# A change to a kernel

A Trainium2 kernel in Tile for eight cores. Each change is traced through the code before it is run; then its result is given, and at the end why.

## The inputs

From the reference program:

~~~python
kernel_name = 'mk_vit_tower_d1_tok_img1024_r4_f1b3a9'
~~~

The reference program's inputs, by name, type and shape, before any split over the cores:

~~~text
x: bfloat16 [32, 3, 96, 96]
L0_tok_W: bfloat16 [256, 768]
L0_tok_b: bfloat16 [256]
L0_tok_class_token: bfloat16 [1, 1, 256]
L0_tok_pos_embedding: bfloat16 [1, 37, 256]
L0_attn_ln1_w: bfloat16 [256]
L0_attn_ln1_b: bfloat16 [256]
L0_attn_q_w: bfloat16 [256, 256]
L0_attn_q_b: bfloat16 [256]
L0_attn_k_w: bfloat16 [256, 256]
L0_attn_k_b: bfloat16 [256]
L0_attn_v_w: bfloat16 [256, 256]
L0_attn_v_b: bfloat16 [256]
L0_attn_o_w: bfloat16 [256, 256]
L0_attn_o_b: bfloat16 [256]
L0_attn_ln2_w: bfloat16 [256]
L0_attn_ln2_b: bfloat16 [256]
L0_attn_fc_w: bfloat16 [1024, 256]
L0_attn_fc_b: bfloat16 [1024]
L0_attn_proj_w: bfloat16 [256, 1024]
L0_attn_proj_b: bfloat16 [256]
L0_ffn_gate_w: bfloat16 [16, 256]
L0_ffn_Wg: bfloat16 [16, 1024, 256]
L0_ffn_Wu: bfloat16 [16, 1024, 256]
L0_ffn_Wd: bfloat16 [16, 256, 1024]
L0_ffn_Sg: bfloat16 [512, 256]
L0_ffn_Su: bfloat16 [512, 256]
L0_ffn_Sd: bfloat16 [256, 512]
~~~

## The kernel

This version passes the check below.

~~~python
from concourse import mybir
import concourse.bass as bass
BF = mybir.dt.bfloat16
F32 = mybir.dt.float32
I32 = mybir.dt.int32
ALU = mybir.AluOpType
AF = mybir.ActivationFunctionType
ET = mybir.EngineType
AX = mybir.AxisListType.X
EPS = 1e-5
ALL = [list(range(8))]
LNEXP = "natural_log_exp_and_others"
GELU = "gelu_and_others"
def input_shard_spec():
    r = ("core_a", "core_b", "hbm")
    return {
        "x": (r, None, None, None),
        "L0_ffn_Wg": (r, None, None),
        "L0_ffn_Wu": (r, None, None),
        "L0_ffn_Wd": (r, None, None),
    }
def kernel(tc, ins, outs):
    nc = tc.nc
    with tc.sbuf_pool(name="sb", bufs=1) as sb, tc.psum_pool(name="ps", bufs=1) as ps:
        with tc.manual_schedule(engines={ET.PE, ET.Activation, ET.DVE}):
            body(tc, nc, sb, ps, ins, outs)
def body(tc, nc, sb, ps, ins, outs):
    V, A, G, T = nc.vector, nc.scalar, nc.gpsimd, nc.tensor
    def ap(n):
        h = ins[n]
        return h[tuple(slice(None) for _ in h.shape)]
    def t(shape, dt, name):
        return sb.tile(shape, dt, name=name)
    cnt = [0]
    cur = []
    def open_m(name, bufs):
        cm = tc.psum_pool(name=name, bufs=1)
        cur[:] = [cm, cm.__enter__(), bufs]
    def close_m():
        cur[0].__exit__(None, None, None)
    def pm(name):
        cnt[0] += 1
        return cur[1].tile([128, 512], F32, name=f"{name}{cnt[0]}", tag="m", bufs=cur[2])
    open_m("ma", 5)
    def ptw():
        cnt[0] += 1
        return ps.tile([128, 1024], BF, name=f"tw{cnt[0]}", tag="tw", bufs=1)
    def pw():
        cnt[0] += 1
        return ps.tile([128, 1024], BF, name=f"w{cnt[0]}", tag="w", bufs=2)
    def mm(out, lhsT, rhs, start, stop):
        return T.matmul(out, lhsT=lhsT, rhs=rhs, start=start, stop=stop, skip_group_check=True)
    def act(out, in_, func, **kw):
        return A.activation(out=out, in_=in_, func=func, **kw)
    A.preload_act_table_set(LNEXP)
    wz = t([128, 512], BF, "wz")
    V.memset(wz[:], 0.0)
    def warm(n, tag="tw", bufs=None):
        cnt[0] += 1
        d = ps.tile([128, 512], F32, name=f"warm{cnt[0]}", tag=tag, bufs=1 if tag == "tw" else 2)
        for _ in range(n):
            mm(d[:], wz[:, 0:128], wz[:], True, True)
    def keep(z, n):
        for _ in range(n):
            mm(z[:], wz[:, 0:128], wz[:], False, False)
    idt = t([128, 128], BF, "idt")
    G.memset(idt[:], 0.0)
    G.affine_select(out=idt[:], in_=idt[:], pattern=[[-1, 128]], compare_op=ALU.not_equal, fill=1.0, base=0, channel_multiplier=1)
    psel = t([96, 6, 2, 32], BF, "psel")
    G.memset(psel[:], 0.0)
    for half in range(2):
        v = psel[:, :, half, half:32:2]
        G.affine_select(out=v, in_=v, pattern=[[-16, 6], [-1, 16]], compare_op=ALU.not_equal, fill=1.0, base=0, channel_multiplier=1)
    Pm = t([39, 148], BF, "Pm")
    G.memset(Pm[:], 0.0)
    G.affine_select(out=Pm[:, 0:144], in_=Pm[:, 0:144], pattern=[[0, 4], [-1, 36]], compare_op=ALU.not_equal, fill=1.0, base=-1, channel_multiplier=1)
    G.affine_select(out=Pm[:, 0:144], in_=Pm[:, 0:144], pattern=[[0, 144]], compare_op=ALU.not_equal, fill=1.0, base=-37, channel_multiplier=1)
    G.affine_select(out=Pm[:, 144:148], in_=Pm[:, 144:148], pattern=[[0, 4]], compare_op=ALU.not_equal, fill=1.0, base=0, channel_multiplier=1)
    G.affine_select(out=Pm[:, 144:148], in_=Pm[:, 144:148], pattern=[[0, 4]], compare_op=ALU.not_equal, fill=1.0, base=-38, channel_multiplier=1)
    ones1 = t([1, 160], BF, "ones1")
    V.memset(ones1[:], 1.0)
    epst = t([128, 2], F32, "epst")
    V.memset(epst[:, 0:1], EPS)
    V.memset(epst[:, 1:2], EPS * EPS)
    def nat(name):
        return sb.tile([128, 4096], BF, name=name, tag=name[:3], bufs=1)
    xr = t([96, 12, 96], BF, "xr")
    nc.sync.dma_start(out=xr[:], in_=ap("x").rearrange("b c h w -> h (b c) w"))
    Wn = t([128, 2, 768], BF, "Wn")
    nc.sync.dma_start(out=Wn[:], in_=ap("L0_tok_W").rearrange("(h d) k -> d h k", h=2))
    ld = lambda out, in_: nc.sync.dma_start(out=out, in_=in_)
    posb = t([39, 256], BF, "posb")
    ld(posb[0:37, :], ap("L0_tok_pos_embedding")[0])
    ld(posb[37:38, :], ap("L0_tok_b").unsqueeze(0))
    ld(posb[38:39, :], ap("L0_tok_class_token")[0])
    qkvn = t([128, 3, 2, 256], BF, "qkvn")
    bqkv = t([1, 768], BF, "bqkv")
    for i, n in enumerate("qkv"):
        ld(qkvn[:, i], ap(f"L0_attn_{n}_w").rearrange("(h d) k -> d h k", h=2))
    for i, n in enumerate("qkv"):
        ld(bqkv[0:1, i * 256:i * 256 + 256], ap(f"L0_attn_{n}_b").unsqueeze(0))
    lnv = t([8, 128], BF, "lnv")
    for i, n in enumerate(["ln1_w", "ln1_b", "ln2_w", "ln2_b"]):
        ld(lnv[2 * i:2 * i + 2, :], ap("L0_attn_" + n).rearrange("(h d) -> h d", h=2))
    on = t([128, 2, 256], BF, "on")
    ld(on[:], ap("L0_attn_o_w").rearrange("(h d) k -> d h k", h=2))
    fcn = t([128, 8, 256], BF, "fcn")
    ld(fcn[:], ap("L0_attn_fc_w").rearrange("(c d) k -> d c k", d=128))
    pjn = t([128, 2, 1024], BF, "pjn")
    ld(pjn[:], ap("L0_attn_proj_w").rearrange("(h d) k -> d h k", h=2))
    ob = t([1, 256], BF, "ob")
    ld(ob[:], ap("L0_attn_o_b").unsqueeze(0))
    fcb = t([1, 1024], BF, "fcb")
    ld(fcb[:], ap("L0_attn_fc_b").unsqueeze(0))
    pjb = t([1, 256], BF, "pjb")
    ld(pjb[:], ap("L0_attn_proj_b").unsqueeze(0))
    gan = t([16, 256], BF, "gan")
    ld(gan[:], ap("L0_ffn_gate_w"))
    Wgt, Wut = nat("Wgn"), nat("Wun")
    Wgn = Wgt[:].rearrange("p (e c k) -> p e c k", e=2, c=8)
    Wun = Wut[:].rearrange("p (e c k) -> p e c k", e=2, c=8)
    Wdn = t([128, 2, 2, 1024], BF, "Wdn")
    Sgn = t([128, 4, 256], BF, "Sgn")
    Sun = t([128, 4, 256], BF, "Sun")
    Sdn = t([128, 2, 512], BF, "Sdn")
    for e in range(2):
        nc.sync.dma_start(out=Wgn[:, e], in_=ap("L0_ffn_Wg")[e].rearrange("(c d) k -> d c k", d=128))
        nc.sync.dma_start(out=Wun[:, e], in_=ap("L0_ffn_Wu")[e].rearrange("(c d) k -> d c k", d=128))
    nc.sync.dma_start(out=Sgn[:], in_=ap("L0_ffn_Sg").rearrange("(c d) k -> d c k", d=128))
    nc.sync.dma_start(out=Sun[:], in_=ap("L0_ffn_Su").rearrange("(c d) k -> d c k", d=128))
    nc.sync.dma_start(out=Sdn[:], in_=ap("L0_ffn_Sd").rearrange("(h d) k -> d h k", h=2))
    for e in range(2):
        nc.sync.dma_start(out=Wdn[:, e], in_=ap("L0_ffn_Wd")[e].rearrange("(h d) k -> d h k", h=2))
    units = []
    def evac(i, out, in_):
        if i % 2 == 0:
            V.tensor_copy(out=out, in_=in_)
        else:
            A.copy(out=out, in_=in_)
    def queue(dst, blocks):
        for k in range(0, len(blocks), 4):
            units.append((dst, k * 128, blocks[k:k + 4]))
    def pmb():
        cnt[0] += 1
        return cur[1].tile([128, 1024], BF, name=f"mw{cnt[0]}", tag="m", bufs=cur[2])
    def bg_pe(n=2, pool=pw):
        pt = pool()
        todo = [units.pop(0) for _ in range(n)]
        for j, src in enumerate(b for u in todo for b in u[2]):
            T.transpose(pt[:, j * 128:j * 128 + 128], src, idt[:])
        return pt, todo
    def bg_ev(eng, work):
        pt, todo = work
        assert all(u[0] is todo[0][0] for u in todo)
        k, n = todo[0][1], 512 * len(todo)
        evac(eng, todo[0][0][:, k:k + n], pt[:, 0:n])
    def bg(eng, n=2):
        bg_ev(eng, bg_pe(n))
    woT = t([128, 2, 256], BF, "woT")
    fcT = t([128, 8, 2, 128], BF, "fcT")
    pjT = t([128, 8, 256], BF, "pjT")
    WgT = t([128, 2, 8, 2, 128], BF, "WgT")
    WuT = t([128, 2, 8, 2, 128], BF, "WuT")
    WdT = t([128, 2, 8, 256], BF, "WdT")
    SgT = t([128, 4, 2, 128], BF, "SgT")
    SuT = t([128, 4, 2, 128], BF, "SuT")
    SdT = t([128, 4, 256], BF, "SdT")
    queue(fcT[:].rearrange("p c k n -> p (c k n)"), [fcn[:, c, kh * 128:kh * 128 + 128] for c in range(8) for kh in range(2)])
    queue(woT[:].rearrange("p k n -> p (k n)"), [on[:, dh, kh * 128:kh * 128 + 128] for kh in range(2) for dh in range(2)])
    queue(pjT[:].rearrange("p c d -> p (c d)"), [pjn[:, dh, c * 128:c * 128 + 128] for c in range(8) for dh in range(2)])
    for e in range(2):
        for dst, src in ((WgT, Wgn), (WuT, Wun)):
            queue(dst[:, e].rearrange("p c k n -> p (c k n)"), [src[:, e, c, kh * 128:kh * 128 + 128] for c in range(8) for kh in range(2)])
    queue(SgT[:].rearrange("p c k n -> p (c k n)"), [Sgn[:, c, kh * 128:kh * 128 + 128] for c in range(4) for kh in range(2)])
    queue(SuT[:].rearrange("p c k n -> p (c k n)"), [Sun[:, c, kh * 128:kh * 128 + 128] for c in range(4) for kh in range(2)])
    queue(SdT[:].rearrange("p c d -> p (c d)"), [Sdn[:, dh, c * 128:c * 128 + 128] for c in range(4) for dh in range(2)])
    for e in range(2):
        queue(WdT[:, e].rearrange("p c d -> p (c d)"), [Wdn[:, e, dh, c * 128:c * 128 + 128] for c in range(8) for dh in range(2)])
    warm(8)
    xs = t([96, 8, 148], BF, "xs")
    Wr = t([128, 2, 8, 96], BF, "Wr")
    xps = [pm("xp")[0:96, 0:192] for _ in range(5)] + [ps.tile([128, 512], F32, name="xp5", tag="w", bufs=2)[0:96, 0:192]]
    xsv = xs[:, :, 0:144].rearrange("p q (b gh g) -> p gh b g q", b=4, gh=6)
    for gh in range(6):
        for half in range(2):
            for c in range(3):
                mm(xps[gh][32 * c:32 * c + 32, :].rearrange("p (b g q) -> p b g q", b=4, g=6), psel[:, gh, half],
                   xr[:].rearrange("h (b c) (g hf q) -> h c hf b g q", c=3, hf=2, q=8)[:, c, half], half == 0, half == 1)
        evac(gh, xsv[:, gh], xps[gh].rearrange("p (b g q) -> p b g q", b=4, g=6))
    warm(2)
    V.tensor_copy(out=Wr[:, 0], in_=Wn[:, 0].rearrange("d (p q) -> d q p", q=8))
    A.copy(out=Wr[:, 1], in_=Wn[:, 1].rearrange("d (p q) -> d q p", q=8))
    WT = t([96, 8, 256], BF, "WT")
    wts = [pw(), pw()] + [cur[1].tile([128, 1024], BF, name=f"wt{i}", tag="m", bufs=5) for i in range(2)]
    for k in range(4):
        for j in range(4):
            q, h = k * 2 + j // 2, j % 2
            T.transpose(wts[k][0:96, j * 128:(j + 1) * 128], Wr[:, h, q], idt[:])
        evac(k, WT[:, k * 2:k * 2 + 2].rearrange("p q d -> p (q d)"), wts[k][0:96, 0:512])
    wt4 = cur[1].tile([128, 1024], BF, name="wt4", tag="m", bufs=5)
    h0p = [pm("h0")[0:74, 0:256] for _ in range(2)]
    for g in range(2):
        mm(h0p[g], Pm[:, g * 74:g * 74 + 74], posb[:], True, False)
        n = 74 if g == 0 else 70
        for q in range(8):
            mm(h0p[g][0:n], xs[:, q, g * 74:g * 74 + n], WT[:, q], False, q == 7)
    wqkv = t([128, 2, 768], BF, "wqkv")
    wtl = []
    for i in range(3):
        pt = pw() if i < 2 else wt4
        wtl.append(pt)
        for kh in range(2):
            for dh in range(2):
                T.transpose(pt[:, kh * 256 + dh * 128:kh * 256 + dh * 128 + 128], qkvn[:, i, dh, kh * 128:kh * 128 + 128], idt[:])
    zA, zB = pm("zA"), pm("zB")
    pt = ptw()
    T.transpose(pt[:, 0:8], lnv[:], idt[0:8, 0:8])
    mm(zA[:], ones1[:, 0:128], bqkv[:, 0:512], True, False)
    for j in range(4):
        mm(zB[32 * j:32 * j + 32, :], ones1[:, 128:160], bqkv[:, 256:768], True, False)
    def stats(src, name):
        st = t([74, 2, 6], F32, name + "st")
        mv = t([74, 2, 2], F32, name + "mv")
        return st, mv
    def stat(src, st, mv, g):
        V.bn_stats(out=st[:, g], in_=src[g] if isinstance(src, list) else src[:, g])
        V.bn_aggr(out=mv[:, g], in_=st[:, g])
    lt = t([74, 2], F32, "lt")
    def rstd(mv, r, g, scale=1.0, bias=0):
        act(lt[:, g:g + 1], mv[:, g, 1:2], AF.Ln, scale=scale, bias=epst[0:74, bias:bias + 1])
        return act(r[:, g:g + 1], lt[:, g:g + 1], AF.Exp, scale=-0.5)
    def add_ln(x, a, b, st, mv, r):
        for g in range(2):
            V.tensor_tensor(out=x[:, g], in0=a[:, g], in1=b[g], op=ALU.add)
        for g in range(2):
            V.bn_stats(out=st[:, g], in_=x[:, g])
        for g in range(2):
            V.bn_aggr(out=mv[:, g], in_=st[:, g])
        act(lt[:], mv[:, :, 1], AF.Ln, scale=1.0, bias=epst[0:74, 0:1])
        act(r[:], lt[:], AF.Exp, scale=-0.5)
    st1, mv1 = stats(h0p, "l1")
    r1, r1x = t([74, 2], F32, "r1"), t([74, 2], F32, "r1x")
    xn = t([74, 2, 256], BF, "xn")
    h0 = t([74, 2, 256], F32, "h0")
    x1 = t([74, 2, 256], F32, "x1")
    for g in range(2):
        stat(h0p, st1, mv1, g)
        rstd(mv1, r1, g, 1.0 + EPS, 1)
    lnT = t([128, 8], F32, "lnT")
    V.tensor_copy(out=lnT[:], in_=pt[:, 0:8])
    def wq(i, eng):
        evac(eng, wqkv[:, :, i * 256:i * 256 + 256], wtl[i][:, 0:512].rearrange("p (k d) -> p k d", k=2))
    for g in range(2):
        V.tensor_scalar(out=xn[:, g], in0=h0p[g], scalar1=mv1[:, g, 0:1], scalar2=r1[:, g:g + 1], op0=ALU.subtract, op1=ALU.mult)
    wq(2, 1)
    wq(0, 1)
    wq(1, 1)
    keep(zA, 2)
    def featmajor(src, dst, wi, vonly=False):
        pt = ptw()
        for g in range(2):
            for kh in range(2):
                T.transpose(pt[:, kh * 148 + g * 74:kh * 148 + g * 74 + 74], src[:, g, kh * 128:kh * 128 + 128], idt[0:74, 0:74])
        for kh in range(2):
            s = pt[:, kh * 148:kh * 148 + 148]
            d = dst[:, kh, 0:148]
            if wi is None:
                if kh == 0:
                    V.tensor_copy(out=dst[:, :, 0:148], in_=pt[:, 0:296].rearrange("p (k n) -> p k n", k=2))
            elif kh == 0 or vonly:
                V.tensor_scalar(out=d, in0=s, scalar1=lnT[:, wi + kh:wi + kh + 1], scalar2=lnT[:, wi + 2 + kh:wi + 3 + kh], op0=ALU.mult, op1=ALU.add)
            else:
                act(d, s, AF.Identity, scale=lnT[:, wi + 1:wi + 2], bias=lnT[:, wi + 3:wi + 4])
    xnT = t([128, 2, 160], BF, "xnT")
    G.memset(xnT[:, :, 148:160], 0.0)
    featmajor(xn, xnT, 0, True)
    zV = pm("zV")
    mm(zV[:, 0:256], ones1[:, 0:128], bqkv[:, 512:768], True, False)
    for j in range(4):
        mm(zV[32 * j:32 * j + 32, 256:320], ones1[:, 128:160], bqkv[:, 64 * j:64 * j + 64], False, False)
    bg(1)
    for kh in range(2):
        mm(zA[:], xnT[:, kh, 0:128], wqkv[:, kh, 0:512], False, kh == 1)
    for kh in range(2):
        for j in range(4):
            mm(zB[32 * j:32 * j + 32, :], xnT[:, kh, 128:160], wqkv[:, kh, 256:768], False, kh == 1)
    for kh in range(2):
        mm(zV[:, 0:256], xnT[:, kh, 0:128], wqkv[:, kh, 512:768], False, kh == 1)
    for kh in range(2):
        for j in range(4):
            mm(zV[32 * j:32 * j + 32, 256:320], xnT[:, kh, 128:160], wqkv[:, kh, 64 * j:64 * j + 64], False, kh == 1)
    def phi_exp(z, n, name):
        e = t([128, n], BF, name + "e")
        act(e[:], z, AF.Exp)
        return e
    def phi_min(e):
        V.tensor_scalar(out=e[:], in0=e[:], scalar1=1.0, scalar2=None, op0=ALU.min)
    def phi(z, e, n, name):
        r = t([128, n], BF, name)
        V.scalar_tensor_tensor(out=r[:], in0=z, scalar=1.0, in1=e[:], op0=ALU.add, op1=ALU.max)
        return r
    vA = t([128, 17, 16], BF, "vA")
    vB = t([128, 17, 16], BF, "vB")
    G.memset(vA[:, 16, :], 1.0)
    G.memset(vB[:, 16, :], 1.0)
    eA = phi_exp(zA[:], 512, "qkA")
    ekB = phi_exp(zB[:, 0:256], 256, "kB")
    eqB = phi_exp(zV[:, 256:320], 64, "qB")
    A.copy(out=vA[:, 0:16, :], in_=zV[:, 0:256].rearrange("p (h e) -> p e h", h=16))
    A.copy(out=vB[:, 0:16, :], in_=zB[:, 256:512].rearrange("p (h e) -> p e h", h=16))
    bg(1)
    for g in range(2):
        A.copy(out=h0[:, g], in_=h0p[g])
    w1 = bg_pe(1)
    w2 = bg_pe(2, ptw)
    phi_min(eA)
    phi_min(ekB)
    qkA = phi(zA[:], eA, 512, "qkA")
    phi_min(eqB)
    jobs = [(qkA[:, 64 * c:64 * c + 64], qkA[:, 256:512], vA, V) for c in range(4)]
    prs, p2s, Sbs = {}, {}, {}
    def prod1(n):
        q, k, v, E = jobs[n]
        pr = sb.tile([128, 4, 16, 16], BF, name=f"pr{n}", tag="pr", bufs=5)
        E.tensor_tensor(out=pr[:], in0=q.rearrange("p (h d) -> p h d", h=4).unsqueeze(2).to_broadcast([128, 4, 16, 16]),
                        in1=k.rearrange("p (h d) -> p h d", h=16).unsqueeze(1).to_broadcast([128, 4, 16, 16]), op=ALU.mult)
        prs[n] = pr
    def sum1(n, S):
        for d in range(16):
            mm(S, idt[:], prs[n][:].rearrange("p h g d -> p (h g) d")[:, :, d], d == 0, d == 15)
        Sb = t([128, 4, 16], BF, f"Sb{n}")
        A.copy(out=Sb[:].rearrange("p h g -> p (h g)"), in_=S)
        Sbs[n] = Sb
    def prod2(n):
        q, k, v, E = jobs[n]
        p2 = sb.tile([128, 4, 17, 16], BF, name=f"p2{n}", tag="p2", bufs=5)
        E.tensor_tensor(out=p2[:], in0=Sbs[n][:].unsqueeze(2).to_broadcast([128, 4, 17, 16]),
                        in1=v[:].unsqueeze(1).to_broadcast([128, 4, 17, 16]), op=ALU.mult)
        p2s[n] = p2
    atA = t([128, 256], BF, "atA")
    atB = t([128, 64], BF, "atB")
    NDs = []
    def sum2(n):
        ND = pm("ND")
        NDs.append(ND)
        for d in range(16):
            mm(ND[:, 0:68], idt[:], p2s[n][:].rearrange("p h e g -> p (h e) g")[:, :, d], d == 0, d == 15)
    def norm(n):
        ndv = NDs[n][:, 0:68].rearrange("p (h e) -> p h e", e=17)
        rc = t([128, 4], F32, f"rc{n}")
        V.reciprocal(out=rc[:], in_=ndv[:, :, 16])
        at = atA[:, 64 * n:64 * n + 64] if n < 4 else atB[:]
        V.tensor_tensor(out=at.rearrange("p (h e) -> p h e", e=16), in0=ndv[:, :, 0:16], in1=rc[:].unsqueeze(2).to_broadcast([128, 4, 16]), op=ALU.mult)
    prod1(0)
    kB = phi(zB[:, 0:256], ekB, 256, "kB")
    qB = phi(zV[:, 256:320], eqB, 64, "qB")
    jobs.append((qB[:], kB[:], vB, G))
    prod1(4)
    sum1(0, pm("S")[:, 0:64])
    bg_ev(1, w1)
    bg(1)
    prod1(1)
    prod1(2)
    sum1(1, pm("S")[:, 0:64])
    for g in range(2):
        rstd(mv1, r1x, g)
    prod2(0)
    prod1(3)
    sum1(2, pm("S")[:, 0:64])
    w3 = bg_pe()
    prod2(1)
    sum1(4, pm("S")[:, 0:64])
    prod2(4)
    bg_ev(1, w2)
    bg_ev(1, w3)
    for g in range(2):
        G.tensor_scalar(out=x1[:, g], in0=h0[:, g], scalar1=mv1[:, g, 0:1], scalar2=r1x[:, g:g + 1], op0=ALU.subtract, op1=ALU.mult)
    sum1(3, pm("S")[:, 0:64])
    prod2(2)
    prod2(3)
    sum2(0)
    bg(1)
    norm(0)
    sum2(1)
    norm(1)
    bg(1)
    sum2(2)
    norm(2)
    sum2(3)
    norm(3)
    sum2(4)
    norm(4)
    aT = t([128, 2, 148], BF, "aT")
    pt = ptw()
    for kh in range(2):
        T.transpose(pt[:, kh * 128:kh * 128 + 128], atA[:, kh * 128:kh * 128 + 128], idt[:])
    T.transpose(pt[0:64, 256:384], atB[:], idt[:])
    T.transpose(pt[64:128, 256:384], atB[:], idt[:])
    V.tensor_copy(out=aT[:, :, 0:128], in_=pt[:, 0:256].rearrange("p (k n) -> p k n", k=2))
    bv = pt[:, 256:384].rearrange("p (a b n) -> p a b n", a=2, b=2)
    V.tensor_copy(out=aT[0:64, :, 128:148], in_=bv[0:64, :, 0, 0:20])
    V.tensor_copy(out=aT[64:128, :, 128:148], in_=bv[64:128, :, 1, 0:20])
    op = [pm("op")[0:74, 0:256] for _ in range(2)]
    x2 = t([74, 2, 256], F32, "x2")
    st2, mv2 = stats(x2, "l2")
    r2 = t([74, 2], F32, "r2")
    xn2 = t([74, 2, 256], BF, "xn2")
    for g in range(2):
        mm(op[g], ones1[:, 0:74], ob[:], True, False)
        for _ in range(3):
            mm(op[g], wz[:, 0:74], wz[:, 0:256], False, False)
    for g in range(2):
        for kh in range(2):
            mm(op[g], aT[:, kh, g * 74:g * 74 + 74], woT[:, kh], False, kh == 1)
    z = [pm("z") for _ in range(3)]
    zg_ = ((0, 3), (3, 6), (6, 8))
    gaT = t([128, 2, 16], BF, "gaT")
    pt = ptw()
    for kh in range(2):
        T.transpose(pt[:, kh * 16:kh * 16 + 16], gan[:, kh * 128:kh * 128 + 128], idt[0:16, 0:16])
    for i, (c0, c1) in enumerate(zg_):
        for c in range(c0, c1):
            mm(z[i][:, (c - c0) * 148:(c - c0) * 148 + 148], fcb[:, c * 128:c * 128 + 128], ones1[:, 0:148], c == c0, False)
    works = [bg_pe(), bg_pe()]
    add_ln(x2, x1, op, st2, mv2, r2)
    V.tensor_copy(out=gaT[:].rearrange("p k e -> p (k e)"), in_=pt[:, 0:32])
    A.preload_act_table_set(GELU)
    bg_ev(1, works[0])
    for g in range(2):
        V.tensor_scalar(out=xn2[:, g], in0=x2[:, g], scalar1=mv2[:, g, 0:1], scalar2=r2[:, g:g + 1], op0=ALU.subtract, op1=ALU.mult)
    hx = t([74, 2, 256], F32, "hx")
    G.tensor_tensor(out=hx[:], in0=h0[:], in1=x2[:], op=ALU.add)
    warm(1)
    xn2T = t([128, 2, 148], BF, "xn2T")
    featmajor(xn2, xn2T, 4, True)
    bg_ev(0, works[1])
    gT = t([128, 8, 148], BF, "gT")
    sel = t([4, 128], BF, "sel")
    G.memset(sel[:], 0.0)
    for b in (0, -2):
        G.affine_select(out=sel[:], in_=sel[:], pattern=[[-1, 2], [0, 64]], compare_op=ALU.not_equal, fill=1.0, base=b, channel_multiplier=1)
    blk = t([128, 128], BF, "blk")
    G.memset(blk[:], 0.0)
    G.memset(blk[0:64, 0:64], 1.0)
    G.memset(blk[64:128, 64:128], 1.0)
    ji = t([128, 1], I32, "ji")
    G.iota(ji[0:64], pattern=[[0, 1]], base=0, channel_multiplier=1)
    G.iota(ji[64:128], pattern=[[0, 1]], base=0, channel_multiplier=1)
    jf = t([128, 1], F32, "jf")
    V.tensor_copy(out=jf[:], in_=ji[:])
    th0 = t([128, 1], F32, "th0")
    de = t([128, 1], F32, "de")
    ti = t([128, 1], I32, "ti")
    V.tensor_scalar(out=ti[:], in0=ji[:], scalar1=24, scalar2=1 << 23, op0=ALU.logical_shift_left, op1=ALU.bitwise_or)
    V.tensor_scalar(out=th0[:], in0=ti[:].bitcast(F32), scalar1=1.0, scalar2=None, op0=ALU.mult)
    nz = t([128, 1], F32, "nz")
    V.tensor_scalar(out=nz[:], in0=jf[:], scalar1=0.5, scalar2=None, op0=ALU.is_gt)
    V.tensor_tensor(out=th0[:], in0=th0[:], in1=nz[:], op=ALU.mult)
    n1 = t([128, 1], F32, "n1")
    V.tensor_scalar(out=n1[:], in0=jf[:], scalar1=1.5, scalar2=-0.25, op0=ALU.is_gt, op1=ALU.mult)
    V.tensor_scalar(out=n1[:], in0=n1[:], scalar1=1.0, scalar2=None, op0=ALU.add)
    V.tensor_tensor(out=de[:], in0=th0[:], in1=n1[:], op=ALU.mult)
    dB = t([128, 4, 128], BF, "dB")
    V.tensor_scalar(out=dB[:, 0], in0=blk[:], scalar1=de[:], scalar2=None, op0=ALU.mult)
    W2 = t([128, 4, 2], BF, "W2")
    for i in range(1, 4):
        V.tensor_scalar(out=dB[:, i], in0=blk[:], scalar1=3.0 / 64 ** i, scalar2=None, op0=ALU.mult)
    for i in range(4):
        V.tensor_copy(out=W2[:, i], in_=dB[:, i, 0:128:64])
    cj = t([128, 4], F32, "cj")
    base = 1.0
    cfin = 1.0 - sum(3.0 / 64 ** i for i in range(1, 4))
    for i in range(1, 4):
        V.tensor_scalar(out=cj[:, i:i + 1], in0=jf[:], scalar1=3.0 / 64 ** i, scalar2=1.0 - sum(3.0 / 64 ** q for q in range(1, i)), op0=ALU.mult, op1=ALU.add)
    id4 = idt[0:4, 0:4]
    onesb = t([128, 128], BF, "onesb")
    G.memset(onesb[:], 1.0)
    tri = t([128, 128], BF, "tri")
    G.memset(tri[:], 1.0)
    G.affine_select(out=tri[:], in_=tri[:], pattern=[[1, 128]], compare_op=ALU.is_ge, fill=0.0, base=0, channel_multiplier=-1)
    ioi = t([128, 148], I32, "ioi")
    G.iota(ioi[:], pattern=[[1, 148]], base=1, channel_multiplier=0)
    iob = t([128, 148], BF, "iob")
    G.tensor_copy(out=iob[:], in_=ioi[:])
    selc = t([18, 9, 2, 64], BF, "selc")
    G.memset(selc[:], 0.0)
    G.affine_select(out=selc[:].rearrange("p c e j -> p (c e) j"), in_=selc[:].rearrange("p c e j -> p (c e) j"), pattern=[[-1, 18], [0, 64]], compare_op=ALU.not_equal, fill=1.0, base=0, channel_multiplier=1)
    selq = t([4, 2, 64], BF, "selq")
    G.memset(selq[:], 0.0)
    for b in (0, -2):
        G.affine_select(out=selq[:, :, 21], in_=selq[:, :, 21], pattern=[[-1, 2]], compare_op=ALU.not_equal, fill=1.0, base=b, channel_multiplier=1)
    is1 = t([128, 1], F32, "is1")
    G.memset(is1[0:64], 0.0)
    G.memset(is1[64:128], 1.0)
    jp = t([128, 3], F32, "jp")
    for q in range(3):
        V.tensor_scalar(out=jp[:, q:q + 1], in0=jf[:], scalar1=float(64 * q + 1), scalar2=None, op0=ALU.add)
    for i, (c0, c1) in enumerate(zg_):
        for c in range(c0, c1):
            o = z[i][:, (c - c0) * 148:(c - c0) * 148 + 148]
            for kh in range(2):
                mm(o, fcT[:, c, kh], xn2T[:, kh], False, kh == 1)
        act(gT[:, c0:c1].rearrange("p c n -> p (c n)"), z[i][:, 0:(c1 - c0) * 148], AF.Gelu)
    A.preload_act_table_set(LNEXP)
    pp = [pm("pp")[0:74, 0:256] for _ in range(2)]
    for g in range(2):
        mm(pp[g], ones1[:, 0:74], pjb[:], True, False)
    for cs in ((0, 1, 2), (3, 4, 5), (6, 7)):
        for g in range(2):
            for c in cs:
                mm(pp[g], gT[:, c, g * 74:g * 74 + 74], pjT[:, c], False, c == 7)
    works = [bg_pe(), bg_pe(), bg_pe(2, pmb)]
    h1 = t([74, 2, 256], F32, "h1")
    h1b = t([74, 2, 256], BF, "h1b")
    st3, mv3 = stats(h1, "l3")
    r3 = t([74, 2], F32, "r3")
    hn = t([74, 2, 256], BF, "hn")
    warm(1)
    add_ln(h1, hx, pp, st3, mv3, r3)
    for w_ in works[:2]:
        bg_ev(1, w_)
    wk3 = works[2]
    G.tensor_copy(out=h1b[:], in_=h1[:])
    for g in range(2):
        V.tensor_scalar(out=hn[:, g], in0=h1[:, g], scalar1=mv3[:, g, 0:1], scalar2=r3[:, g:g + 1], op0=ALU.subtract, op1=ALU.mult)
    hna = t([128, 9, 256], BF, "hna")
    with tc.collective(replica_groups=ALL, shared_outs=[hna[:]], sems=1) as cc:
        (s,) = cc.sems
        k = cc.remote_dma_broadcast_einops(hna[0:74, 0:8, :], hn[:, 0, :], remote_sem=s, repeat="R p f -> S p R f")
        k = cc.remote_dma_broadcast_einops(hna[74:128, 0:8, :], hn[0:54, 1, :], remote_sem=s, repeat="R p f -> S p R f")
        k = cc.remote_dma_broadcast_einops(hna[:, 8, :], hn[54:70, 1, :], remote_sem=s, repeat="R p f -> S (R p) f")
        cc.wait_inc(s, 48, acquire=[hna[:]])
    hnT = t([128, 2, 148], BF, "hnT")
    featmajor(hn, hnT, None, True)
    work = bg_pe()
    lg = pm("lg")[0:74, 0:32].rearrange("p (g e) -> p g e", g=2)
    for g in range(2):
        for kh in range(2):
            mm(lg[:, g], hnT[:, kh, g * 74:g * 74 + 74], gaT[:, kh], kh == 0, kh == 1)
    nmx = t([74, 2], F32, "nmx")
    V.tensor_reduce(out=nmx[:], in_=lg, axis=AX, op=ALU.max, negate=True)
    bg_ev(0, work)
    warm(3)
    ex = t([74, 2, 16], F32, "ex")
    sm = t([74, 2], F32, "sm")
    for g in range(2):
        act(ex[:, g], lg[:, g], AF.Exp, bias=nmx[:, g:g + 1], accum_out=sm[:, g:g + 1])
    bg_ev(1, wk3)
    V.reciprocal(out=sm[:], in_=sm[:])
    wt = t([74, 2, 8, 2, 2], BF, "wt")
    hi = wt[:, :, :, 0, :]
    lo_ = wt[:, :, :, 1, :]
    exv = ex[:].rearrange("p g (s e) -> p g s e", e=2)
    V.tensor_tensor(out=hi, in0=exv, in1=sm[:].unsqueeze(2).unsqueeze(3).to_broadcast([74, 2, 8, 2]), op=ALU.mult)
    for g in range(2):
        V.scalar_tensor_tensor(out=lo_[:, g], in0=exv[:, g], scalar=sm[:, g:g + 1], in1=hi[:, g], op0=ALU.mult, op1=ALU.subtract)
    bg(1)
    pt = ptw()
    for g in range(2):
        T.transpose(pt[0:32, g * 74:g * 74 + 74], wt[:, g].rearrange("p s t e -> p (s t e)"), idt[0:74, 0:74])
    wT = t([32, 148], BF, "wT")
    V.tensor_copy(out=wT[:], in_=pt[0:32, 0:148])
    key = t([4, 8, 148], BF, "key")
    with tc.collective(replica_groups=ALL, shared_outs=[key[:]], sems=1) as cc:
        (s,) = cc.sems
        cc.remote_dma_broadcast_einops(key[:], wT[:], remote_sem=s, rearrange="R (S q) n -> S q R n")
        cc.wait_inc(s, 16, acquire=[key[:]])
    bg(1)
    warm(2)
    close_m()
    open_m("mb", 1)
    La, Lb = (cur[1].tile([128, 1024], F32, name=n) for n in ("La", "Lb"))
    for i, l in enumerate((La, Lb)):
        mm(l[:, 0:512], sel[:], key[:, 4 * i:4 * i + 4, 0:128], True, True)
        mm(l[:, 512:592], sel[:], key[:, 4 * i:4 * i + 4, 128:148], True, True)
    klo = t([4, 8, 16], BF, "klo")
    G.tensor_copy(out=klo[:], in_=key[:, :, 128:144])
    kt = pm("kt")
    kv = kt[:, 0:36].rearrange("p (c q) -> p c q", q=4)
    ktb = t([128, 9, 4], BF, "ktb")
    ktf = t([128, 9, 2], F32, "ktf")
    KP = 148.0 - 592 / 2.0
    junk1 = t([128, 592], BF, "junk1")
    junk2 = t([128, 592], BF, "junk2")
    msk = t([128, 4], BF, "msk")
    lo = t([128, 1], F32, "lo")
    lo2 = t([128, 2], F32, "lo2")
    sp, sp2 = kt[:, 128:144], kt[:, 64:66]
    tcur = th0
    for it in range(4):
        cd = t([128, 1], F32, f"cd{it}")
        ca = t([128, 1], F32, f"ca{it}")
        V.tensor_scalar(out=junk1[:], in0=La[:, 0:592], scalar1=tcur[:], scalar2=KP, op0=ALU.is_ge, op1=ALU.subtract, accum_out=cd[:])
        if it == 0:
            for c in range(9):
                lhs = key[:, c, 0:128] if c < 8 else klo[:].rearrange("p r i -> p (r i)")
                mm(kv[:, c], lhs, id4, True, True)
        work = bg_pe()
        warm(1)
        act(junk2[:], Lb[:, 0:592], AF.Sign, scale=-1.0, bias=tcur[:], accum_out=ca[:])
        if it == 0:
            A.copy(out=ktb[:], in_=kv)
            G.tensor_tensor(out=ktf[:], in0=ktb[:, :, 0:2], in1=ktb[:, :, 2:4], op=ALU.add)
        if it == 3:
            A.preload_act_table_set(GELU)
        bg_ev(1, work)
        V.scalar_tensor_tensor(out=msk[:, it:it + 1], in0=ca[:], scalar=-0.5, in1=cd[:], op0=ALU.mult, op1=ALU.is_ge)
        tn = t([128, 1], F32, f"tn{it}")
        if it == 0:
            mm(sp[:, 0:1], dB[:, 0], msk[:, 0:1], True, True)
            mm(sp2, msk[:, 0:1].to_broadcast([128, 128]), W2[:, 0], True, True)
            V.tensor_copy(out=lo[:], in_=sp[:, 0:1])
            V.tensor_tensor(out=tn[:], in0=cj[:, 1:2], in1=lo[:], op=ALU.mult)
            V.tensor_copy(out=lo2[:], in_=sp2)
        elif it < 3:
            for i in range(1, it + 1):
                mm(sp[:, it:it + 1], dB[:, i], msk[:, i:i + 1], i == 1, i == it)
            V.tensor_scalar(out=tn[:], in0=sp[:, it:it + 1], scalar1=cj[:, it + 1:it + 2], scalar2=lo[:], op0=ALU.add, op1=ALU.mult)
        tcur = tn
    for i in range(1, 4):
        mm(sp[:, 10:12], msk[:, i:i + 1].to_broadcast([128, 128]), W2[:, i], i == 1, i == 3)
    warm(2)
    thr = t([128, 2], F32, "thr")
    V.scalar_tensor_tensor(out=thr[:], in0=sp[:, 10:12], scalar=cfin, in1=lo2[:], op0=ALU.add, op1=ALU.mult)
    mk = t([128, 10, 2], BF, "mk")
    G.memset(mk[:, 9], 0.0)
    V.tensor_tensor(out=mk[:, 0:9], in0=ktf[:], in1=thr[:].unsqueeze(1).to_broadcast([128, 9, 2]), op=ALU.is_ge)
    close_m()
    open_m("mc", 5)
    pin = pm("pin")
    pv = pin[:, 0:20].rearrange("p (c e) -> p c e", e=2)
    mm(pin[:, 0:20], tri[:], mk[:].rearrange("p c e -> p (c e)"), True, False)
    for s_ in range(1, 10):
        mm(pv[:, s_:10], onesb[:], mk[:, 0:10 - s_], False, s_ == 9)
    warm(2)
    pos = t([128, 18], BF, "pos")
    V.tensor_tensor(out=pos[:], in0=pin[:, 0:18], in1=mk[:, 0:9].rearrange("p c e -> p (c e)"), op=ALU.mult)
    posd = t([128, 18, 2], BF, "posd")
    V.tensor_copy(out=posd[:], in_=pos[:].unsqueeze(2).to_broadcast([128, 18, 2]))
    ncl = t([128, 2], F32, "ncl")
    V.tensor_copy(out=ncl[:], in_=pin[:, 18:20])
    pt = ptw()
    T.transpose(pt[0:18, 0:128], pos[:], idt[:])
    posT = t([18, 128], BF, "posT")
    V.tensor_copy(out=posT[:], in_=pt[0:18, 0:128])
    oh = nat("Wgn_oh")[:, 0:2664].rearrange("p (c j) -> p c j", c=18)
    for c0, c1 in ((0, 4), (4, 8), (8, 13), (13, 18)):
        n = c1 - c0
        V.tensor_tensor(out=oh[:, c0:c1].rearrange("p c (a b) -> p c a b", b=2),
                        in0=iob[:].rearrange("p (a b) -> p a b", b=2).unsqueeze(1).to_broadcast([128, n, 74, 2]),
                        in1=posd[:, c0:c1].unsqueeze(2).to_broadcast([128, n, 74, 2]), op=ALU.is_equal)
    pra, prb, prc = pm("pra"), pm("prb"), pm("prc")
    posr = t([128, 1184], BF, "posr")
    for c in range(9):
        o = (pra, prb, prc)[c // 4][:, c % 4 * 128:c % 4 * 128 + 128]
        mm(o, selc[:, c].rearrange("p e j -> p (e j)"), posT[:], True, True)
    A.copy(out=posr[:, 0:512], in_=pra[:])
    A.copy(out=posr[:, 512:1024], in_=prb[:])
    A.copy(out=posr[:, 1024:1152], in_=prc[:, 0:128])
    nt = t([128, 1], F32, "nt")
    G.tensor_tensor(out=nt[:], in0=ncl[:, 1:2], in1=ncl[:, 0:1], op=ALU.subtract)
    G.tensor_tensor(out=nt[:], in0=nt[:], in1=is1[:], op=ALU.mult)
    G.tensor_tensor(out=nt[:], in0=nt[:], in1=ncl[:, 0:1], op=ALU.add)
    G.tensor_scalar(out=nt[:], in0=nt[:], scalar1=-1.0, scalar2=148.0, op0=ALU.mult, op1=ALU.add)
    V.tensor_scalar(out=posr[:, 1152:1184], in0=iob[:, 0:32], scalar1=nt[:], scalar2=150.0, op0=ALU.is_le, op1=ALU.mult)
    ohT = nat("Wun_ohT")[:, 0:3552].rearrange("p (q n) -> p q n", q=3)
    xg = t([128, 2, 2, 150], BF, "xg")
    G.memset(xg[:, :, :, 148], 0.0)
    for e in range(2):
        G.tensor_copy(out=xg[:, :, e, 149], in_=hnT[:, :, 144])
    ga = [pm("ga"), pm("ga")]
    for kh in range(2):
        for c in range(9):
            mm(ga[kh][:, 0:296], hna[:, c, kh * 128:kh * 128 + 128], oh[:, 2 * c:2 * c + 2].rearrange("p e j -> p (e j)"), c == 0, c == 8)
    V.tensor_copy(out=xg[:, 0, :, 0:148], in_=ga[0][:, 0:296].rearrange("p (e j) -> p e j", e=2))
    A.copy(out=xg[:, 1, :, 0:148], in_=ga[1][:, 0:296].rearrange("p (e j) -> p e j", e=2))
    for q in range(3):
        V.tensor_scalar(out=ohT[:, q], in0=posr[:], scalar1=jp[:, q:q + 1], scalar2=None, op0=ALU.is_equal)
    cnt[0] += 1
    wsp = ps.tile([128, 512], F32, name=f"wsp{cnt[0]}", tag="tw", bufs=1)
    def wsum(q, j0, m):
        for e in range(2):
            o = wsp[64 * e:64 * e + m, 2 * q:2 * q + 2]
            if q == 2:
                mm(wsp[64 * e:64 * e + 64, 4:5], selq[:, e], key[:, 0, 144:145], True, False)
                mm(wsp[64 * e:64 * e + 64, 5:6], onesb[0:1, 0:64], idt[0:1, 1:2], False, False)
            for c in range(9):
                mm(o, oh[:, 2 * c + e, j0:j0 + m], ktb[:, c, e:4:2], c == 0 and q < 2, c == 8)
    wsum(0, 0, 64)
    hT = t([128, 2, 8, 150], BF, "hT")
    for e in range(2):
        for c0, c1 in ((0, 3), (3, 6), (6, 8)):
            n = (c1 - c0) * 150
            zg, zu = pm("zg"), pm("zu")
            for z, w in ((zg, WgT), (zu, WuT)):
                for c in range(c0, c1):
                    for kh in range(2):
                        mm(z[:, (c - c0) * 150:(c - c0) * 150 + 150], w[:, e, c, kh], xg[:, kh, e], kh == 0, kh == 1)
            gl = sb.tile([128, 450], BF, name=f"gl{e}{c0}", tag="gl", bufs=3)
            act(gl[:, 0:n], zg[:, 0:n], AF.Gelu)
            V.tensor_tensor(out=hT[:, e, c0:c1].rearrange("p c n -> p (c n)"), in0=gl[:, 0:n], in1=zu[:, 0:n], op=ALU.mult)
    wsum(1, 64, 64)
    wsum(2, 128, 20)
    ws = t([128, 3, 2], F32, "ws")
    V.tensor_copy(out=ws[:].rearrange("p a b -> p (a b)"), in_=wsp[:, 0:6])
    wsel = t([128, 3], F32, "wsel")
    V.tensor_tensor(out=wsel[:], in0=ws[:, :, 0], in1=ws[:, :, 1], op=ALU.add)
    eo = t([128, 3, 256], BF, "eo")
    G.memset(eo[:, 2], 0.0)
    for q, (j0, m) in enumerate(((0, 64), (64, 64), (128, 22))):
        eop = pm("eop")
        for c in range(8):
            for e in range(2):
                mm(eop[64 * e:64 * e + m, 0:256], hT[:, e, c, j0:j0 + m], WdT[:, e, c], c == 0, c == 7)
        if q < 2:
            V.tensor_scalar(out=eo[:, q], in0=eop[:, 0:256], scalar1=wsel[:, q:q + 1], scalar2=None, op0=ALU.mult)
        else:
            V.tensor_scalar(out=eo[0:m, q], in0=eop[0:m, 0:256], scalar1=wsel[0:m, q:q + 1], scalar2=None, op0=ALU.mult)
            act(eo[64:64 + m, q], eop[64:64 + m, 0:256], AF.Copy, scale=wsel[64:64 + m, q:q + 1])
    hsT = t([128, 4, 148], BF, "hsT")
    sgu = []
    for c0, c1 in ((0, 2), (2, 4)):
        zg, zu = pm("sg"), pm("su")
        sgu.append((zg, zu))
        for z, w in ((zg, SgT), (zu, SuT)):
            for c in range(c0, c1):
                for kh in range(2):
                    mm(z[:, (c - c0) * 148:(c - c0) * 148 + 148], w[:, c, kh], hnT[:, kh], kh == 0, kh == 1)
        gs = sb.tile([128, 450], BF, name=f"gs{c0}", tag="gl", bufs=3)
        act(gs[:, 0:296], zg[:, 0:296], AF.Gelu)
        V.tensor_tensor(out=hsT[:, c0:c1].rearrange("p c n -> p (c n)"), in0=gs[:, 0:296], in1=zu[:, 0:296], op=ALU.mult)
    part = t([128, 10, 256], BF, "part")
    for c in range(0, 10, 2):
        sc = pm("sc")
        for b in range(2):
            n = 128 if c + b < 9 else 32
            for q in range(3) if c + b < 9 else (2,):
                mm(sc[0:n, b * 256:b * 256 + 256], ohT[:, q, (c + b) * 128:(c + b) * 128 + n], eo[:, q], q == 0 or c + b == 9, q == 2)
        if c < 8:
            evac(c // 2, part[:, c:c + 2].rearrange("p c d -> p (c d)"), sc[:])
        else:
            V.tensor_copy(out=part[:, 8], in_=sc[:, 0:256])
            A.copy(out=part[0:32, 9], in_=sc[0:32, 256:512])
    RA = t([128, 8, 256], BF, "RA")
    RB = t([128, 256], BF, "RB")
    RC = t([32, 256], BF, "RC")
    with tc.collective(replica_groups=ALL, shared_outs=[RA[:], RB[:], RC[:]], sems=2) as cc:
        s, s2 = cc.sems
        cc.remote_dma_broadcast_einops(RA[:], part[:, 0:8, :], remote_sem=s, rearrange="R p S f -> S p R f")
        cc.remote_dma_broadcast_einops(RB[:], part[:, 8, :], remote_sem=s2, rearrange="R (S p) f -> S (R p) f")
        cc.remote_dma_broadcast_einops(RC[:], part[0:32, 9, :], remote_sem=s2, rearrange="R (S p) f -> S (R p) f")
        cc.wait_inc(s, 16, acquire=[RA[:]])
        cc.wait_inc(s2, 32, acquire=[RB[:], RC[:]])
    assert not units, len(units)
    sBw = t([128, 8, 20], BF, "sBw")
    sCw = t([32, 8, 20], BF, "sCw")
    G.memset(sBw[:], 0.0)
    G.memset(sCw[:], 0.0)
    G.affine_select(out=sBw[:], in_=sBw[:], pattern=[[-16, 8], [-1, 20]], compare_op=ALU.not_equal, fill=1.0, base=0, channel_multiplier=1)
    G.affine_select(out=sCw[:], in_=sCw[:], pattern=[[-4, 8], [-1, 20]], compare_op=ALU.not_equal, fill=1.0, base=16, channel_multiplier=1)
    G.memset(sBw[:, :, 16:20], 0.0)
    G.memset(sCw[:, :, 0:16], 0.0)
    sB = t([128, 20], BF, "sB")
    sC = t([32, 20], BF, "sC")
    for dst, src in ((sB, sBw), (sC, sCw)):
        G.tensor_tensor(out=src[:, 0:4], in0=src[:, 0:4], in1=src[:, 4:8], op=ALU.add)
        G.tensor_tensor(out=src[:, 0:2], in0=src[:, 0:2], in1=src[:, 2:4], op=ALU.add)
        G.tensor_tensor(out=dst[:], in0=src[:, 0], in1=src[:, 1], op=ALU.add)
    shf = t([74, 128], BF, "shf")
    G.memset(shf[:], 0.0)
    G.affine_select(out=shf[:], in_=shf[:], pattern=[[-1, 128]], compare_op=ALU.not_equal, fill=1.0, base=74, channel_multiplier=1)
    fpA, fpB = pm("fpA"), pm("fpB")
    mm(fpA[:, 0:256], idt[0:74, :], h1b[:, 0], True, False)
    mm(fpA[:, 0:256], shf[:], h1b[:, 1], False, False)
    for c in range(4):
        mm(fpA[:, 0:256], hsT[:, c, 0:128], SdT[:, c], False, False)
    mm(fpB[0:20, 0:256], idt[0:74, 54:74], h1b[:, 1], True, False)
    for c in range(4):
        mm(fpB[0:20, 0:256], hsT[:, c, 128:148], SdT[:, c], False, False)
    FA = t([128, 256], BF, "FA")
    FB = t([20, 256], BF, "FB")
    for r in range(8):
        mm(fpA[:, 0:256], idt[:], RA[:, r], False, r == 7)
    V.tensor_copy(out=FA[:], in_=fpA[:, 0:256])
    mm(fpB[0:20, 0:256], sB[:], RB[:], False, False)
    mm(fpB[0:20, 0:256], sC[:], RC[:], False, True)
    A.copy(out=FB[:], in_=fpB[0:20, 0:256])
    OH = [t([128, 8, 256], BF, f"OA{h}") for h in range(2)]
    OB = t([20, 8, 256], BF, "OB")
    with tc.collective(replica_groups=ALL, shared_outs=[OH[0][:], OH[1][:], OB[:]], sems=3) as cc:
        s, s3, s2 = cc.sems
        for h in range(2):
            cc.remote_dma_broadcast_einops(OH[h][64 * h:64 * h + 64], FA[64 * h:64 * h + 64], remote_sem=(s, s3)[h], repeat="R p f -> S p R f")
        cc.remote_dma_broadcast_einops(OB[:], FB[:], remote_sem=s2, repeat="R p f -> S p R f")
        cc.wait_inc(s, 16, acquire=[OH[0][:]])
        cc.wait_inc(s3, 16, acquire=[OH[1][:]])
        cc.wait_inc(s2, 16, acquire=[OB[:]])
    o = outs[0][:, :, :].rearrange("(r b) n d -> b n r d", b=4)
    nc.sync.dma_start(out=o[0, 1:37], in_=OH[0][0:36])
    A.dma_start(out=o[1, 1:29], in_=OH[0][36:64])
    nc.sync.dma_start(out=o[1, 29:37], in_=OH[1][64:72])
    A.dma_start(out=o[2, 1:37], in_=OH[1][72:108])
    nc.sync.dma_start(out=o[3, 1:21], in_=OH[1][108:128])
    A.dma_start(out=o[3, 21:37], in_=OB[0:16])
    nc.sync.dma_start(out=o[:, 0], in_=OB[16:20])
    close_m()
~~~

## The check

Each version is built for the chip and then run in the instruction-level simulator with its race detector on. The run must end, and the outputs must be finite and agree with the reference within bounds. A version can fail by a data race, a semaphore race, a deadlock, NaN or inf, wrong values, a read of memory that it has not written, or a refusal by the build. The simulator fills memory that was never written with NaN and refuses most reads of bytes that still belong to an earlier tile. Tile gives a tile its slot at its first write; tiles of one tag take their slots in the order in which the code first writes them, while other ready work may be reordered; a deadlock over slots is found when the kernel is built. The race detector takes semaphore waits and drains, with what follows from them, as order. Queue order serves between TensorE's matmuls and transposes, except in the row-tile case below; on another engine it does not order a compute instruction's write after an earlier compute instruction's read, whatever the distance. It also counts as data races, when nothing orders them, two engines on one PSUM bank and 32-partition quadrant, reads included; two matmuls from different row tiles of one tiling mode into one bank and quadrant; and two Pool instructions in which different Q7 cores both read or both write the same 16 partitions, the cores being counted from each operand's start partition. A wait on an engine's compute instruction covers its earlier compute instructions. Most reads of SBUF or PSUM bytes last written under another tensor's name are refused, padding included.

## Change 1, to the kernel above

~~~diff
--- before.py
+++ after.py
@@ -358,24 +358,25 @@
     prod1(4)
     sum1(0, pm("S")[:, 0:64])
     bg_ev(1, w1)
-    bg(1)
+    w3 = bg_pe()
     prod1(1)
     prod1(2)
     sum1(1, pm("S")[:, 0:64])
-    for g in range(2):
-        rstd(mv1, r1x, g)
+    bg_ev(1, w3)
     prod2(0)
     prod1(3)
     sum1(2, pm("S")[:, 0:64])
+    rstd(mv1, r1x, 0)
     w3 = bg_pe()
     prod2(1)
     sum1(4, pm("S")[:, 0:64])
     prod2(4)
+    sum1(3, pm("S")[:, 0:64])
+    rstd(mv1, r1x, 1)
+    for g in range(2):
+        G.tensor_scalar(out=x1[:, g], in0=h0[:, g], scalar1=mv1[:, g, 0:1], scalar2=r1x[:, g:g + 1], op0=ALU.subtract, op1=ALU.mult)
     bg_ev(1, w2)
     bg_ev(1, w3)
-    for g in range(2):
-        G.tensor_scalar(out=x1[:, g], in0=h0[:, g], scalar1=mv1[:, g, 0:1], scalar2=r1x[:, g:g + 1], op0=ALU.subtract, op1=ALU.mult)
-    sum1(3, pm("S")[:, 0:64])
     prod2(2)
     prod2(3)
     sum2(0)
@@ -407,7 +408,7 @@
     xn2 = t([74, 2, 256], BF, "xn2")
     for g in range(2):
         mm(op[g], ones1[:, 0:74], ob[:], True, False)
-        for _ in range(3):
+        for _ in range(1):
             mm(op[g], wz[:, 0:74], wz[:, 0:256], False, False)
     for g in range(2):
         for kh in range(2):
@@ -430,7 +431,7 @@
         V.tensor_scalar(out=xn2[:, g], in0=x2[:, g], scalar1=mv2[:, g, 0:1], scalar2=r2[:, g:g + 1], op0=ALU.subtract, op1=ALU.mult)
     hx = t([74, 2, 256], F32, "hx")
     G.tensor_tensor(out=hx[:], in0=h0[:], in1=x2[:], op=ALU.add)
-    warm(1)
+    warm(2)
     xn2T = t([128, 2, 148], BF, "xn2T")
     featmajor(xn2, xn2T, 4, True)
     bg_ev(0, works[1])
~~~

### Trace

1. Hunks in the diff's order.
 - Hunk 1a: `bg(1)` becomes `w3 = bg_pe()`, with `bg_ev(1, w3)` placed after `sum1(1, ...)`. Touches PSUM tag "w" (2 slots), `units`, `pjT`.
 - Hunk 1b: the `rstd(mv1, r1x, g)` loop is split: g=0 after `sum1(2)`, g=1 after `sum1(3)`. Touches `lt`, `r1x`, ScalarE order.
 - Hunk 1c: `sum1(3, ...)` and the two Pool writes of `x1` move ahead of `bg_ev(1, w2)` and `bg_ev(1, w3)`. Touches tags "m", "tw" and "w", `Sb3`, `x1`.
 - Hunk 2: filler matmuls into `op[g]` go from 3 to 1.
 - Hunk 3: `warm(1)` becomes `warm(2)`, tag "tw".

2. Units by hand. `queue` makes 4 units for fcT, 1 woT, 4 pjT, then 4 each of Wg/Wu. The first two `bg(1)` calls take fcT 0-1 and 2-3. `w1 = bg_pe(1)` takes woT and `w2 = bg_pe(2, ptw)` takes pjT 0-1. The new first `w3` pops pjT 2-3, and the second `w3` pops WgT e0 0-1. The old `bg(1)` and `w3` popped the same pairs, so the closing `assert not units` sees the same count. Within each pair `u[0] is todo[0][0]` holds, since both units carry one call's `dst`.

3. Does rebinding `w3` lose an evacuation? The order is `w3 = bg_pe()`, `bg_ev(1, w3)`, then `w3 = bg_pe()`, later `bg_ev(1, w3)`. Each value is evacuated once before or after its own rebinding, so pjT 512:1024 pairs and WgT are all written.

4. Can tag "w" stall for ever with 2 slots? Its tiles here are w1, w3a, w3b, then the `bg(1)` after `sum2(0)`. `bg_ev(1, w1)` precedes the w3a transposes in code; w3a is live across `sum1(1)`; `bg_ev(1, w3)` precedes w3b. At most one of w3a and w3b is live beside nothing older, because w1 is already evacuated. The tile after w3b comes after w3b's evacuation. Each slot wait points back to an earlier line, and PE, ScalarE and VectorE follow code order, so no cycle can form.

5. Is "tw" freed in time? w2 holds its one slot until `bg_ev(1, w2)`. The next "tw" writer is `pt = ptw()` for `aT`, after `norm(4)`. The lines moved across w2's evacuation take only tag "m" or SBUF.

6. Tag "m", five slots. First writes run S0, S1, S2, S4, S3, then ND0 to ND4, the same sequence as before. At S0 the two `h0` tiles have been copied by `A.copy(out=h0[:, g], ...)`, with zA, zB and zV beside them. The readers of zB and zV (`kB`, `qB`) stand before `sum1(0)`. Every S is read by the `A.copy` inside its own `sum1`. Does moving S3 earlier find its product? `prod1(3)` stands before `sum1(2)`, and `prod2(3)` still follows `sum1(3)`.

7. Is `r1x` or `lt` read early? `rstd(mv1, r1x, 0)` writes column 0, `rstd(mv1, r1x, 1)` column 1, both ahead of the `G.tensor_scalar` loop that reads `r1x[:, g:g + 1]`. Each writes and reads its own `lt` column; the next full writer of `lt` is `add_ln`, much later. The functions Ln, Exp and Copy run between `preload_act_table_set(LNEXP)` and the GELU load, so the set remains right. `h0` is written before `phi_min(eA)`, and `x1` is first read in `add_ln(x2, x1, ...)`.

8. Pool side: `prod2(4)` stays ahead of the `x1` instructions in code, as before, with unchanged operands, all in SBUF and starting at partition 0. The Trainium skill warns of different Q7 cores touching the same partitions; with every operand at partition 0, each core stays on its own 16. The ScalarE to Pool dependence through `r1x` is a tracked tile access.

9. Bank conflicts: w3a's PE writes and ScalarE evacuation share one bank, but that reader depends on the transposes. S tiles lie in other banks, since here tags "m" and "w" are in two pools that are open together and share no slot.

10. Filler in `op[g]`: `wz` is zero, flags False/False, after the bias matmul with start True. The Trainium skill's PSUM page has a matmul without `first_mm` add where the bit is set, so one zero add or three give the same sum, and the aT matmuls still close the group.

11. `warm(2)` writes one "tw" tile twice from the same row tile, start True each, queue order on TensorE. The earlier "tw" tile's reader, the `gaT` copy, stands before it, and `featmajor` takes the slot after it. Nothing reads the warm tile.

12. Weighing: no fault found on any printed line. The riskiest new access is the delayed read of w3a, closed by `bg_ev(1, w3)` standing ahead of the rebinding and of w3b's first write. The forecast is a pass, with residual doubt over ScalarE reordering against the builder's generated waits.

Verdict before the run: it passes the check (chance of passing: 95 in 100).

### Result

The version passed the check.

## Why change 1 passed

A near version read memory that it had not written, or went out of bounds:

~~~text
concourse.bass_interp.WorkerFailure: Worker process crashed during simulation: 1 (exit code 1), 2 (exit code 1), 3 (exit code 1), 4 (exit code 1), 5 (exit code 1), 6 (exit code 1), 7 (exit code 1), 8 (exit code 1)
Worker 1 raised RuntimeError: Attempt to read data for sbuf tensor r1x_337 (id: 48) accessed memory that's uninitialized
(The other workers' errors are in this exception's `raised`, and on stderr.)
~~~

From that version to this one:

~~~diff
--- before.py
+++ after.py
@@ -372,8 +372,8 @@
     sum1(4, pm("S")[:, 0:64])
     prod2(4)
-    for g in range(2):
-        G.tensor_scalar(out=x1[:, g], in0=h0[:, g], scalar1=mv1[:, g, 0:1], scalar2=r1x[:, g:g + 1], op0=ALU.subtract, op1=ALU.mult)
     sum1(3, pm("S")[:, 0:64])
     rstd(mv1, r1x, 1)
+    for g in range(2):
+        G.tensor_scalar(out=x1[:, g], in0=h0[:, g], scalar1=mv1[:, g, 0:1], scalar2=r1x[:, g:g + 1], op0=ALU.subtract, op1=ALU.mult)
     bg_ev(1, w2)
     bg_ev(1, w3)
~~~

The change splits the `rstd` loop that fills `r1x`: column 0 is now written after `sum1(2, ...)` and column 1 only after `sum1(3, ...)`. The easiest break is the Pool loop writing `x1`, which reads `r1x[:, g:g + 1]` for both g. This version holds because that loop stands below `rstd(mv1, r1x, 1)`.

The near version differs in just that placement: its loop follows `prod2(4)`, ahead of `sum1(3, ...)` and `rstd(mv1, r1x, 1)`. At g=1 it reads column 1 before any line has written it. The message names `r1x_337` as uninitialized and no instruction, but `r1x` has no other reader in the printed code, and column 0 is written above the loop, so the refused read is this one.

The rule comes from the code and the check: Tile derives dependencies from accesses in the order the code traces them, so a read placed before its write is not made to wait for that write, and the simulator refuses most reads of unwritten bytes, this one included. Moving the loop down makes the write an earlier access, and the read then waits for ScalarE's Exp.

The other moves hold too: `bg_ev(1, w3)` stands before `w3` is rebound, and `sum1(3, ...)` still follows `prod1(3)` and precedes `prod2(3)`.

The trace in hindsight. The forecast was right. Step 7 decided it: both `rstd` lines precede the `G.tensor_scalar` loop, exactly the order the near version lacks.

Step 3 misnames the columns: `queue` puts pjT units 2-3 at offsets 1024 and 1536, so the first `w3` fills pjT columns 1024:2048, not "512:1024", and the second fills only the first 1024 columns of WgT for e = 0. Its conclusion stands, since the first `w3` is evacuated before the rebinding and the second is evacuated later.

Step 4 is false in part: "At most one of w3a and w3b is live beside nothing older, because w1 is already evacuated". `bg_ev(1, w1)` only precedes w3a's transposes in the code; nothing makes it finish first, and the two "w" slots let both tiles be live together. The no-stall conclusion stands on its other ground, that each slot wait points to an earlier line.

Step 12 names w3a's late evacuation as the riskiest access; the near version shows it was `r1x` column 1. The pass settles its doubt about ScalarE order in the simulator; a chip is not run.

To carry over. When a loop that writes a tile column by column is split and its parts moved, check that every reader of the whole tile stands in the code below the last part.
